# A change to a kernel

A Trainium2 kernel in raw Bass. Each change is traced through the code before it is run; then its result is given, and at the end why.

## The inputs

From the reference program:

~~~python
kernel_name = 'mk_hybrid_d1_jaxref_r8_7b8462'
~~~

The reference program's inputs, by name, type and shape:

~~~text
L0_attn_a_x: float32 [2, 1024, 128]
L0_attn_a_Wq: float32 [128, 1024]
L0_attn_a_Wkv: float32 [128, 128]
L0_attn_a_Wout: float32 [1024, 128]
L0_attn_a_bout: float32 [128]
L0_attn_a_rel_emb: float32 [32, 16]
L0_attn_b_qkv_w: float32 [128, 384]
L0_attn_b_qkv_b: float32 [384]
L0_attn_b_w1_write: float32 [128, 64]
L0_attn_b_w2_write: float32 [128, 64]
L0_attn_b_w1_read: float32 [128, 64]
L0_attn_b_w2_read: float32 [128, 64]
L0_attn_b_kv_geo_w: float32 [128, 256]
L0_attn_b_out_w: float32 [128, 128]
L0_attn_b_out_b: float32 [128]
L0_attn_b_kv_gate: float32 []
L0_attn_b_mem_scale: float32 [16]
L0_attn_b_decay_logits: float32 [16]
L0_ffn_router_w: float32 [128, 8]
L0_ffn_w1: float32 [8, 128, 512]
L0_ffn_b1: float32 [8, 512]
L0_ffn_w2: float32 [8, 512, 128]
L0_ffn_b2: float32 [8, 128]
~~~

## The kernel

This version passes the check below. Parts that the changes do not touch are left out, as marked.

~~~python
import numpy as np
import concourse.bass as bass
from concourse import mybir
from contextlib import ExitStack
F32 = mybir.dt.float32
F32R = mybir.dt.float32r
BF16 = mybir.dt.bfloat16
I32 = mybir.dt.int32
ALU = mybir.AluOpType
ACT = mybir.ActivationFunctionType
AX = mybir.AxisListType
P = 128
BATCH, SEQ, D = 2, 1024, 128
TOK = BATCH * SEQ
TILES = TOK // P
QT = SEQ // P
BANK = 512
BLK = BANK // P
EPS = 1e-5
MASKED = 1e30
A_HEADS, A_DH = 16, 64
# ... lines 22 to 24 left out
B_HEADS, B_DH = 16, 8
GRP = 4
# ... lines 27 to 29 left out
E, F, CAP = 8, 512, TOK // 8
FB = F // P
SLOTS = E * CAP
DW = D + 4
class Chain:
    def __init__(self, eng, sem):
        self.eng, self.sem, self.n = eng, sem, 0
# ... lines 37 to 40 left out
class Phase:
# ... lines 42 to 46 left out
    def sem(self, name):
        sem = self.ctx.enter_context(self.nc.semaphore(f"{self.name}_{name}"))
        self.used.append(sem)
        return sem
    def psum(self, name, shape):
        return self.ctx.enter_context(self.nc.psum_tensor(f"{self.name}_{name}", shape, F32))
    def sb(self, name, shape, dt=F32):
        return self.ctx.enter_context(self.nc.sbuf_tensor(f"{self.name}_{name}", shape, dt))
    def block(self):
        return self.ctx.enter_context(self.nc.Block())
    def __exit__(self, *a):
        out = self.ctx.__exit__(*a)
# ... lines 59 to 67 stand in the diff
        xn_ready, turned, copied = ph.sem("xn_ready"), ph.sem("turned"), ph.sem("copied")
        block = ph.block()
        if beside is not None:
            beside(block)
        @block.vector
# ... lines 73 to 81 stand in the diff
            nc.vector.tensor_scalar(var[:, :], mv[:, :, 1], EPS, None, ALU.add).then_inc(var_ready, 1)
            dve.wait_ge(dev_ready, 1)
            link(nc.vector.reciprocal(rstd[:, :], dev[:, :]))
            for i in range(TILES):
                nc.vector.tensor_scalar(xn[:, i, 0:D], X[:, i, :], mv[:, i, 0:1], rstd[:, i:i + 1],
                                        ALU.subtract, ALU.mult).then_inc(xn_ready, 1)
        @block.scalar
        def _(act):
            act.wait_ge(var_ready, 1)
            nc.scalar.activation(dev[:, :], var[:, :], ACT.Sqrt).then_inc(dev_ready, 1)
            for g in range(TILES // BLK):
                act.wait_ge(turned, g + 1)
                b, at = g // (QT // BLK), 1 + (g % (QT // BLK)) * BANK
                nc.scalar.activation(xnT[:, b, at:at + BANK], bank[g][:, :], ACT.Copy).then_inc(copied, 1)
        @block.tensor
        def _(pe):
            for i in range(TILES):
                pe.wait_ge(xn_ready, i + 1)
                j = i % BLK
# ... lines 101 to 111 stand in the diff
        kept, row = ph.sb("kept", [P, TILES, E]), ph.sb("row", [P, TILES, E])
        m1, m2, m3, m4, m5, found = (ph.sb(n, [P, TILES]) for n in ("m1", "m2", "m3", "m4", "m5", "found"))
        bank = [ph.psum(f"bank{i}", [P, BANK]) for i in range(NC)]
        logit = ph.psum("logit", [P, BANK // E, E])
        count = [ph.psum(f"count{i}", [P, BANK // E, E]) for i in range(2)]
        chain, var_ready, dev_ready = ph.sem("chain"), ph.sem("var_ready"), ph.sem("dev_ready")
        xn_ready, turned, copied, routed = ph.sem("xn_ready"), ph.sem("turned"), ph.sem("copied"), ph.sem("routed")
# ... lines 119 to 125 stand in the diff
        def _(pe):
            def turn(c):
                for j in range(BLK):
                    i = c * BLK + j
                    pe.wait_ge(xn_ready, i + 1)
                    ins = nc.tensor.transpose(bank[c][:, j * P:(j + 1) * P], xn[:, i, 0:D], ident[:, :])
                ins.then_inc(turned, 1)
# ... lines 133 to 138 left out
            def counts(c):
# ... lines 140 to 144 left out
                for i in range(c * BLK):
                    nc.tensor.matmul(out[:, 0:BLK, :], ones_bf[:, :], mask_bf[:, i:i + 1, :].to_broadcast([P, BLK, E]), start=False, stop=False)
                for s in range(1, BLK):
                    ins = nc.tensor.matmul(out[:, s:BLK, :], ones_bf[:, :], mask_bf[:, c * BLK:(c + 1) * BLK - s, :], start=False, stop=s == BLK - 1)
# ... lines 149 to 156 stand in the diff
                    turn(c + 1)
                counts(c)
        @block.scalar
        def _(act):
# ... lines 161 to 164 left out
            def copy(c):
                act.wait_ge(turned, c + 1)
                b, at = c // (QT // BLK), 1 + (c % (QT // BLK)) * BANK
                nc.scalar.activation(xnT[:, b, at:at + BANK], bank[c][:, :], ACT.Copy).then_inc(copied, 1)
# ... lines 169 to 171 left out
            for c in range(1, NC):
                copy(c)
            act.wait_ge(ranked, NC)
            nc.scalar.activation(ex[:, :, :], rank[:, :, :], ACT.Exp).then_inc(exped, 1)
        @block.vector
        def _(dve):
# ... lines 178 to 187 stand in the diff
                link(ins)
                rows = slice(parts[k].start, parts[k].stop)
                nc.vector.tensor_scalar(var[:, rows], mv[:, rows, 1], EPS, None, ALU.add).then_inc(var_ready, 1)
            def inverse(k):
                rows = slice(parts[k].start, parts[k].stop)
                dve.wait_ge(dev_ready, k + 1)
                link(nc.vector.reciprocal(rstd[:, rows], dev[:, rows]))
            def normal(c):
                for i in range(c * BLK, (c + 1) * BLK):
                    nc.vector.tensor_scalar(xn[:, i, 0:D], X[:, i, :], mv[:, i, 0:1], rstd[:, i:i + 1],
                                            ALU.subtract, ALU.mult).then_inc(xn_ready, 1)
            def choose(c):
# ... lines 200 to 206 left out
                link(nc.vector.tensor_tensor(chunk(mask, c), chunk(best, c), wide(chunk(m2, c)), ALU.is_equal))
            def place(c):
                here = count[c % 2][:, 0:BLK, :]
                dve.wait_ge(counted, c + 1)
                nc.vector.scalar_tensor_tensor(chunk(kept, c), here, float(CAP), chunk(mask, c), ALU.is_le, ALU.mult)
                link(nc.vector.tensor_tensor(chunk(row, c), here, chunk(spare_e, c), ALU.subtract))
# ... lines 213 to 229 stand in the diff
            for c in range(1, NC):
                choose(c)
                place(c)
            dve.wait_ge(exped, 1)
            nc.vector.tensor_reduce(m3[:, :], ex[:, :, :], AX.X, ALU.max)
            link(nc.vector.tensor_reduce(m4[:, :], ex[:, :, :], AX.X, ALU.add))
            link(nc.vector.reciprocal(m5[:, :], m4[:, :]))
            nc.vector.tensor_tensor(gate[:, :], m3[:, :], m5[:, :], ALU.mult)
        @block.gpsimd
        def _(pool):
            for i in range(TILES):
                if i % BLK == 0:
# ... lines 242 to 248 stand in the diff
    UNITS = GROUPS * HS
    RING, SLOTS_S = 4, 3
    QAT, RAT, YAT = 2, 5, 3
    scale = -(A_DH ** -0.5)
    OWN = [slice(0, A_DH), slice(A_DH, P)]
    def tile(g):
        return g % QT
# ... lines 256 to 290 left out
    slot, kinds = {}, []
# ... lines 292 to 295 left out
    with Phase(nc, name) as ph:
# ... lines 297 to 312 left out
        summed, scaled, added = (ph.sem(n) for n in ("summed", "scaled", "added"))
        block = ph.block()
# ... lines 315 to 328 left out
        def _(pe):
# ... lines 330 to 359 left out
            def turn(g, i, half):
                dst = open_slot(slot["ab"[half], (g, i)])
                if i == 0:
                    pe.wait_ge(exp_done, (g + 1) * HS)
                for jj in range(BLK):
                    ins = nc.tensor.transpose(dst[:, jj * P:(jj + 1) * P], probs(g)[:, 2 * jj + half, i * P:(i + 1) * P], ident[:, :])
                ins.then_inc(slot_filled, 1)
# ... lines 367 to 384 left out
            def project(g):
                b, s = place(g)
                dst = open_slot(slot["y", g])
                pe.wait_ge(scaled, g + 1)
                if g == 0:
                    pe.wait_ge(biased, 1)
                for jj in range(BLK):
                    ins = nc.tensor.matmul(dst[:, 0:P], OT[g % 2][:, jj * P:(jj + 1) * P], woa[:, s * BLK + jj, :],
                                           start=jj == 0, stop=jj == BLK - 1)
                ins.then_inc(slot_filled, 1)
# ... lines 395 to 417 left out
        def _(dve):
            far_no = {t: i for i, t in enumerate(t for t in range(UNITS) if near_cols(t // HS) < P * steps(t // HS))}
            two_no = {t: i for i, t in enumerate(t for t in range(UNITS) if P * steps(t // HS) > BANK)}
            def row_max(g, j):
# ... lines 422 to 429 left out
                if nk > win:
                    least = m_far[:, j:j + 1]
                    nc.vector.tensor_reduce(least, score[t % 2][:, at:at + nk - win], AX.X, ALU.min).then_inc(far_done, 1)
# ... lines 433 to 435 left out
                nc.vector.tensor_tensor_reduce(out=near, in0=near, in1=bias_near[:, s * HS + j, BANK - win:], scale=1.0, scalar=least,
                                               op0=ALU.add, op1=ALU.min, accum_out=m_all[:, j:j + 1]).then_inc(max_done, 1)
            def move(g, i):
                k, u = step_no[g, i], slot["b", (g, i)]
                dve.wait_ge(slot_filled, u + 1)
                if k >= RING:
                    dve.wait_ge(summed, k - RING + 1)
# ... lines 443 to 448 left out
            def scale_sums(g):
                dve.wait_ge(summed, steps_before[g + 1])
                dve.wait_ge(spread, g + 1)
                if g >= 2:
                    dve.wait_ge(slot_filled, slot["y", g - 2] + 1)
                nc.vector.tensor_tensor(OT[g % 2][:, :], o_ps[:, :], R[g % 2][:, :], ALU.mult).then_inc(scaled, 1)
            def add(g):
                b, s = place(g)
                u = slot["y", g]
                dve.wait_ge(slot_filled, u + 1)
                if g == 0:
                    dve.wait_ge(biased, 1)
                if s:
# ... lines 462 to 467 stand in the diff
                    row_max(g, j)
                if j == 0 and g >= 2:
# ... lines 470 to 478 left out
        def _(act):
            def copy_queries(g):
# ... lines 481 to 484 left out
                nc.scalar.activation(raw[g % 2][:, :], bank[u % SLOTS_S][:, :], ACT.Copy, scale=scale).then_inc(copied, 1)
            def high_queries(g, half):
# ... lines 487 to 490 left out
                nc.scalar.activation(QS[g % 2][half].rearrange("p j q -> p (j q)")[own, :], raw[g % 2][own, :], ACT.Copy).then_inc(high_done, 1)
            def exp(t):
# ... lines 493 to 495 left out
                if j == 0 and g >= 2:
                    act.wait_ge(slot_filled, slot["b", (g - 2, steps(g - 2) - 1)] + 1)
# ... lines 498 to 500 left out
            def move(g, i):
                k, u = step_no[g, i], slot["a", (g, i)]
                act.wait_ge(slot_filled, u + 1)
                if k >= RING:
                    act.wait_ge(summed, k - RING + 1)
                nc.scalar.activation(pts[0][k % RING][:, :], bank[u % SLOTS_S][:, :], ACT.Copy).then_inc(moved_a, 1)
            def spread_rows(g):
# ... lines 508 to 511 left out
                nc.scalar.activation(R[g % 2][:, :], bank[u % SLOTS_S][:, :], ACT.Copy).then_inc(spread, 1)
# ... lines 513 to 532 left out
        def _(pool):
# ... lines 534 to 540 left out
            def widen(g):
                pool.wait_ge(inverted, g + 1)
                pool.wait_ge(queries_ready, 2 * min(g + 2, GROUPS))
                if g >= 2:
                    pool.wait_ge(slot_filled, slot["r", g - 2] + 1)
                nc.gpsimd.tensor_copy(wide[g % 2][:, :].rearrange("p (h d) -> p h d", h=HS),
                                      rinv[g % 2][:, :].unsqueeze(2).to_broadcast([P, HS, A_DH])).then_inc(widened, 1)
            split_queries(0)
            pool.wait_ge(queries_ready, 2)
            copies(pool)
            split_queries(1)
            for g in range(GROUPS):
                widen(g)
# ... lines 554 to 560 stand in the diff
    T_STEPS = tuple((c, kt) for c in range(SEQ // BANK) for kt in range((c + 1) * HALF))
    PER = len(S_STEPS)
    GROUPS = BATCH * NG
    STEPS = GROUPS * PER
    LAG = 10
    VW = V9.shape[-1]
    RING, SLOTS_S = 4, 3
# ... lines 568 to 590 left out
    slot = {}
# ... lines 592 to 599 left out
    with Phase(nc, name) as ph:
# ... lines 601 to 616 left out
        block = ph.block()
# ... lines 618 to 629 left out
        def _(pe):
# ... lines 631 to 682 left out
            def turn(u, blocks):
                dst = open_slot(u)
                for j in range(HALF):
                    ins = nc.tensor.transpose(dst[:, j * P:(j + 1) * P], blocks[:, j, :], ident[:, :])
                ins.then_inc(slot_filled, 1)
# ... lines 688 to 712 left out
        def _(dve):
# ... lines 714 to 743 left out
            def normalize(k):
# ... lines 745 to 754 left out
                nc.vector.tensor_tensor(dst, got[:, :, :, 0:B_DH], r[:, :, :].unsqueeze(3).to_broadcast([P, HALF, GRP, B_DH]),
                                        ALU.mult).then_inc(slot_free, 1)
# ... lines 757 to 768 left out
        def _(act):
# ... lines 770 to 776 left out
            for n in range(0, STEPS + 1):
# ... lines 778 to 780 left out
                if n >= 1 and ends_chunk(n - 1):
                    i = chunks_before[n - 1]
                    act.wait_ge(pv_done, n)
                    if i >= 2:
                        act.wait_ge(slot_filled, slot["out", chunk_ends[i - 2]] + 1)
                    nc.scalar.activation(OT[i % 2][:, :], pv[:, :], ACT.Copy).then_inc(out_ready, 1)
        @block.gpsimd
        def _(pool):
            def query_alone(j):
                b, g = j // QT // NG, j // QT % NG
                at = b * SEQ + j % QT * P
                if j >= RING:
                    last = max(m for m in range((j - RING) // QT * PER, ((j - RING) // QT + 1) * PER) if tile_of(m) == j - RING)
                    pool.wait_ge(slot_filled, slot["s", last, GRP - 1] + 1)
                nc.gpsimd.tensor_tensor(alone[j % RING][:, :, :], QS4[:, g, at:at + P].bitcast(F32).unsqueeze(1).to_broadcast([P, GRP, P]),
                                        hmask.unsqueeze(2).to_broadcast([P, GRP, P]), ALU.mult).then_inc(q_alone, 1)
            made = 0
            for n in range(-LAG, STEPS):
                need = tile_of(min(n + LAG + 1, STEPS - 1)) + 3
# ... lines 800 to 805 stand in the diff
                        pool.wait_ge(exp_done, 2 * n + pair + 1)
# ... lines 807 to 863 stand in the diff
        vp = [ph.psum(f"v{i}", [P, BANK]) for i in range(4)]
        k_done, v_done, high = ph.sem("k_done"), ph.sem("v_done"), ph.sem("high")
        block = ph.block()
        beside(block)
        @block.tensor
        def _(pe):
            for g in range(4):
                b, at = g // 2, 1 + (g % 2) * BANK
                nc.tensor.matmul(kp[g][:, :], wkv[:, 0, :], xnT[:, b, at:at + BANK],
                                 start=True, stop=True).then_inc(k_done, 1)
            for i in range(TILES):
                at = 1 + (i % QT) * P
                ins = nc.tensor.matmul(vp[i // BLK][:, (i % BLK) * P:(i % BLK + 1) * P],
                                       xnT[:, i // QT, at:at + P], wkv[:, 1, :], start=True, stop=True)
                if i % BLK == BLK - 1:
                    ins.then_inc(v_done, 1)
        @block.scalar
        def _(act):
            for g in range(4):
                act.wait_ge(k_done, g + 1)
                nc.scalar.activation(KH[:, g * BANK:(g + 1) * BANK], kp[g][:, :], ACT.Copy).then_inc(high, 1)
            for g in range(4):
                act.wait_ge(v_done, g + 1)
                nc.scalar.activation(Vd[:, g * BLK:(g + 1) * BLK, :].rearrange("p t d -> p (t d)"), vp[g][:, :], ACT.Copy)
        @block.vector
        def _(dve):
            for g in range(4):
# ... lines 891 to 897 stand in the diff
        xeT = [ph.sb(f"xeT{i}", [P, CAP]) for i in range(RING)]
        hT = [ph.sb(f"hT{i}", [P, FB, CAP]) for i in range(RING)]
        ye = [ph.sb(f"ye{i}", [P, 2, D]) for i in range(RING)]
        back = ph.sb("back", [P, TILES, D])
        t_ps = [ph.psum(f"t{i}", [P, BANK])[:, 0:CAP] for i in range(RING)]
        h_ps = [ph.psum(f"h{i}", [P, 2, CAP]) for i in range(2 * RING)]
        y_ps = [ph.psum(f"y{i}", [P, BLK, D])[:, 0:2, :] for i in range(RING)]
        turned, xeT_ready, h_done = ph.sem("turned"), ph.sem("xeT_ready"), ph.sem("h_done")
        relu_act, relu_dve, y_done, ye_ready = ph.sem("relu_act"), ph.sem("relu_dve"), ph.sem("y_done"), ph.sem("ye_ready")
# ... lines 907 to 912 stand in the diff
            for e in range(E):
                pool.wait_ge(ye_ready, e + 1)
                for c in range(2):
                    token = xe[:, 2 * e + c, D:D + 1].bitcast(I32)
                    pool.indirect_dma_start(out=ye_dram[:, :], out_offset=bass.IndirectOffsetOnAxis(ap=token, axis=0),
                                            in_=ye[e % RING][:, c, :], in_offset=None).then_inc(returned[e % RING], 16)
        @block.sync
        def _(sp):
            sp.wait_ge(sent, 16 * TILES)
            for e in range(E):
                sp.dma_start(xe[:, 2 * e:2 * e + 2, :], bass.AP(tensor=xe_dram, offset=e * (CAP * DW),
                                                                ap=[[DW, P], [P * DW, 2], [1, DW]])).then_inc(xe_ready[e], 16)
            for i in range(RING):
                sp.wait_ge(returned[i], 32 * (E // RING))
# ... lines 927 to 932 stand in the diff
                pe.wait_ge(xe_ready[e], 16)
                if e >= RING:
                    pe.wait_ge(xeT_ready, e - RING + 1)
                for c in range(2):
                    ins = nc.tensor.transpose(t_ps[e % RING][:, c * P:(c + 1) * P], xe[:, 2 * e + c, 0:D], ident[:, :])
                ins.then_inc(turned, 1)
            def first(e):
                pe.wait_ge(xeT_ready, e + 1)
                pe.wait_ge(weights[e], 48)
# ... lines 942 to 949 left out
            def second(e):
# ... lines 951 to 958 left out
                ins.then_inc(y_done, 1)
# ... lines 960 to 969 left out
        def _(act):
            def copy(e):
                act.wait_ge(turned, e + 1)
                if e >= RING:
                    act.wait_ge(h_done, 2 * (e - RING) + 2)
                nc.scalar.activation(xeT[e % RING][:, :], t_ps[e % RING][:, :], ACT.Copy).then_inc(xeT_ready, 1)
            def relu(e):
                act.wait_ge(h_done, 2 * e + 1)
                if e >= RING:
                    act.wait_ge(y_done, e - RING + 1)
# ... lines 980 to 991 left out
        def _(dve):
            def relu(e):
                dve.wait_ge(h_done, 2 * e + 2)
                if e >= RING:
                    dve.wait_ge(y_done, e - RING + 1)
# ... lines 997 to 1001 left out
            for e in range(E):
                if e + 1 < E:
                    relu(e + 1)
                dve.wait_ge(y_done, e + 1)
                if e >= RING:
# ... lines 1007 to 1016 stand in the diff
    NB = 6
    with Phase(nc, "geo") as ph:
# ... lines 1019 to 1035 left out
        lines, squared, made = ph.sem("lines"), ph.sem("squared"), ph.sem("made")
        read_ready = ph.sem("read_ready")
        turned, used = ph.sem("turned"), ph.sem("used")
# ... lines 1039 to 1042 left out
        block = ph.block()
# ... lines 1044 to 1047 left out
        def _(pool):
            constants()
            pool.wait_ge(zeroed, len(M))
            for k in range(QK):
                g, t = k // 4, k % 4
                dst = QS4[:, g, t * BANK:(t + 1) * BANK]
                pool.wait_ge(q_ready, 2 * k + 2)
                nc.gpsimd.tensor_tensor(dst, dst.bitcast(F32), q_rest[:, g, t * BANK:(t + 1) * BANK], ALU.add)
        @block.tensor
        def _(pe):
            def project(u):
                if u >= NB:
                    pe.wait_ge(g_moved, u - NB + 1)
                out = bank[u % NB]
                for j in range(2):
                    i, o = 2 * u + j, j * 16 * H
                    b, at = i // QT, (i % QT) * P
                    nc.tensor.matmul(out[:, o:o + 64], xnT[:, b, at:at + P], w_geo[:, 0:64], start=True, stop=True)
                    ins = nc.tensor.matmul(out[:, o + 64:o + 256], xnT[:, b, 1 + at:1 + at + P], w_geo[:, 64:256], start=True, stop=True)
                ins.then_inc(g_done, 1)
# ... lines 1068 to 1113 left out
        def _(act):
            def moved(u):
# ... lines 1116 to 1165 left out
        def _(dve):
            link = Chain(dve, chain)
# ... lines 1168 to 1180 left out
            def norms(b, w, sq):
                n2, part = inv[:, b, w, :, :], T2[:, w * QT:(w + 1) * QT, 0:3, :]
# ... lines 1183 to 1278 left out
def prepare_b(nc, xnT, w_kv, kv_bias, gate, KS4, V9, ident):
# ... lines 1280 to 1282 left out
    with Phase(nc, "prep_b") as ph:
# ... lines 1284 to 1288 left out
        kv_done, gated, biased = ph.sem("kv_done"), ph.sem("gated"), ph.sem("biased")
# ... lines 1290 to 1292 left out
        block = ph.block()
        def copies(i, r):
# ... lines 1295 to 1298 left out
        def _(pe):
            def turn(i):
                pe.wait_ge(rep_done, i + 1)
                if i >= NB:
                    pe.wait_ge(k_moved, i - NB + 1)
                for g in range(NG):
                    ins = nc.tensor.transpose(k_ps[i % NB][:, g * P:(g + 1) * P],
                                              rep[i % NB][:, g, :, :, :].rearrange("p a r d -> p (a r d)"), ident[:, :])
                ins.then_inc(k_done, 1)
# ... lines 1308 to 1347 left out
        def _(pool):
            for i in range(TILES):
                nc.gpsimd.memset(V9[:, i, :, B_DH:], 1.0)
                pool.wait_ge(gated, i + 1)
                flat = geo[i % NB][:, :, :, :].rearrange("p w h d -> p (w h d)")
                nc.gpsimd.tensor_tensor(flat, flat, kv_bias[:, :], ALU.add).then_inc(biased, 1)
# ... lines 1354 to 1397 left out
def build(nc, t, out):
    ctx = ExitStack()
    with ctx:
        def sb(name, shape, dt=F32):
            return ctx.enter_context(nc.sbuf_tensor(name, shape, dt))
        def dram(name, shape):
            return nc.dram_tensor(name, shape, F32, kind="Internal")
        X, xn, xnT = sb("X", [P, TILES, D]), sb("xn", [P, TILES, DW]), sb("xnT", [P, BATCH, SEQ + 1])
        tab = sb("tab", [P, TABLE_W])
        col = {k: tab[:, lo:hi] for k, (lo, hi) in COLS.items()}
        ident = col["ident"]
        upper_bf, ones_bf = sb("upper_bf", [P, P], BF16), sb("ones_bf", [P, P], BF16)
        wkv = sb("wkv", [P, 2, 2, A_DH])
        woa, bouta = sb("woa", [P, A_HEADS * A_DH // P, D]), sb("bouta", [P, D])
        router, b1T = sb("router", [P, E]), sb("b1T", [P, FB, E])
        w_geo, qkvw, geow = sb("w_geo", [P, 4, 4 * B_HEADS]), sb("qkvw", [P, 3 * D]), sb("geow", [P, 2 * D])
        w_kv, w_q = sb("w_kv", [P, BANK]), sb("w_q", [P, B_HEADS // GRP, P])
        kv_bias, q_bias = sb("kv_bias", [P, 2 * D]), sb("q_bias", [P, B_HEADS // GRP])
# ... lines 1416 to 1421 stand in the diff
        def row(a, n, offset=0):
            return bass.AP(tensor=a.tensor, offset=offset, ap=[[0, P], [1, n]])
        attn = ExitStack()
        KH, KL = (attn.enter_context(nc.sbuf_tensor(n, [P, TOK], F32R)) for n in ("KH", "KL"))
        Vd = attn.enter_context(nc.sbuf_tensor("Vd", [P, TILES, P], F32))
        wqa = attn.enter_context(nc.sbuf_tensor("wqa", [P, A_HEADS * A_DH], F32))
        bias_near = attn.enter_context(nc.sbuf_tensor("bias_near", [P, A_HEADS, BANK], F32))
        ph = attn.enter_context(Phase(nc, "setup"))
        rel = ph.sb("rel", [BUCKETS + 1, A_HEADS])
        g_sb = ph.sb("g_sb", [A_HEADS, BIAS_M])
        loaded, g_done, g_ready, zeroed = (ph.sem(n) for n in ("loaded", "g_done", "g_ready", "zeroed"))
        g_stored, zfill, late, small = (ph.sem(n) for n in ("g_stored", "zfill", "late", "small"))
        tables_ready, biased, cleared = ph.sem("tables_ready"), ph.sem("biased"), ph.sem("cleared")
# ... lines 1435 to 1438 left out
        block = first.enter_context(nc.Block())
        @block.sync
        def _(sp):
            sp.dma_start(X[:, :, :], t["x"].rearrange("b (t p) d -> p (b t) d", p=P)).then_inc(loaded, 16)
            sp.dma_start(tab[:, :], t["table"]).then_inc(loaded, 16)
            sp.dma_start(rel[0:BUCKETS, :], t["rel_emb"]).then_inc(loaded, 16)
            for i in range(2):
                sp.dma_start(wkv[:, i, :, :], bass.AP(tensor=t["Wkv"].tensor, offset=i * A_DH, ap=[[2 * A_DH, P], [0, 2], [1, A_DH]])
                             ).then_inc(loaded, 16)
            sp.wait_ge(loaded, 16 * 5)
        @block.tensor
        def _(pe):
            pe.wait_ge(loaded, 16 * 5)
            pe.wait_ge(zeroed, 1)
            lo, hi = COLS["bucket"]
            nc.tensor.matmul(g_ps[0:A_HEADS, 0:BIAS_M], rel[:, :], tab[0:BUCKETS + 1, lo:hi], start=True, stop=True).then_inc(g_done, 1)
        @block.vector
        def _(dve):
            nc.vector.memset(rel[BUCKETS:BUCKETS + 1, :], 1.0).then_inc(zeroed, 1)
            nc.vector.memset(bias_near[:, :, 0:BANK - BIAS_W], 0.0)
            nc.vector.memset(xn[:, :, D + 1:], 0.0)
            dve.wait_ge(g_done, 1)
            nc.vector.tensor_copy(g_sb[:, :], g_ps[0:A_HEADS, 0:BIAS_M]).then_inc(g_ready, 1)
            nc.vector.tensor_copy(upper_bf[:, :], col["upper"])
            nc.vector.tensor_scalar(xn[:, :, D].bitcast(I32), col["spare"], -1.0, None, ALU.add)
            nc.vector.tensor_copy(ones_bf[:, :], col["ones"])
        first.close()
        def fills(block):
            @block.sync
            def _(sp):
                sp.wait_ge(g_ready, 1)
                sp.dma_start(by_dist_dram[:, :], g_sb[:, :]).then_inc(g_stored, 16)
                sp.wait_ge(g_stored, 16)
                sp.dma_start(wqa[:, :], t["Wq"]).then_inc(tables_ready, 16)
                for i in range(2):
                    heads = slice(i * A_HEADS // 2, (i + 1) * A_HEADS // 2)
                    sp.dma_start(bias_dram[:, :].rearrange("(h p) w -> h p w", p=P)[heads],
                                 bass.AP(tensor=by_dist_dram, offset=heads.start * BIAS_M + P - 1,
                                         ap=[[BIAS_M, A_HEADS // 2], [-1, P], [1, BIAS_W]])).then_inc(expanded[i], 16)
        def bias_stored(block):
            @block.sync
            def _(sp):
                for i in range(2):
                    heads = slice(i * A_HEADS // 2, (i + 1) * A_HEADS // 2)
                    sp.wait_ge(expanded[i], 16)
                    sp.dma_start(bias_near[:, heads, BANK - BIAS_W:], bias_dram[:, :].rearrange("(h p) w -> p h w", p=P)[:, heads, :]).then_inc(tables_ready, 16)
        def last_loads(block):
            @block.sync
            def _(sp):
# ... lines 1488 to 1494 left out
                ):
                    sp.dma_start(dst, src).then_inc(late, 16)
                for h in range(ROWS // B_HEADS):
                    sp.dma_start(decay[h * B_HEADS:(h + 1) * B_HEADS, :], t["decay_logits"].rearrange("(h a) -> h a", a=1)).then_inc(small, 16)
# ... lines 1499 to 1503 left out
                for f in range(FB):
                    sp.dma_start(b1T[:, f, :], t["b1"][:, f * P:(f + 1) * P].rearrange("e p -> p e"), allow_slow_non_contiguous=True).then_inc(small, 16)
                sp.wait_ge(cleared, 1)
                for k in range(2):
                    sp.dma_start(bass.AP(tensor=xe_dram[k], offset=0, ap=[[DW, P], [P * DW, TILES], [1, DW]]), xn[:, :, :]).then_inc(zfill, 16)
                    sp.dma_start(bass.AP(tensor=ye_dram[k], offset=0, ap=[[D, P], [P * D, TILES], [1, D]]), xn[:, :, 0:D]).then_inc(zfill, 16)
                sp.wait_ge(zfill, 64)
                sp.wait_ge(late, 16 * LATE)
                sp.wait_ge(small, 16 * (ROWS // B_HEADS + GRP * REP + FB))
        def copies(pool):
            nc.gpsimd.memset(xn[:, :, 0:D], 0.0).then_inc(cleared, 1)
            pool.wait_ge(late, 16 * LATE)
            nc.gpsimd.tensor_tensor(X[:, :, :], X[:, :, :], bouta[:, :].unsqueeze(1).to_broadcast([P, TILES, D]),
                                    ALU.add).then_inc(biased, 1)
            nc.gpsimd.tensor_copy(w_kv[:, 0:2 * D], qkvw[:, D:]).then_inc(cleared, 1)
            nc.gpsimd.tensor_copy(w_kv[:, 2 * D:], geow[:, :]).then_inc(cleared, 1)
            nc.gpsimd.tensor_copy(w_q[:, :, :].rearrange("p g (a r d) -> p (g a) r d", a=GRP, r=REP),
                                  qkvw[:, 0:D].rearrange("p (h d) -> p h d", h=B_HEADS).unsqueeze(2).to_broadcast([P, B_HEADS, REP, B_DH])).then_inc(cleared, 1)
# ... lines 1522 to 1527 left out
            pool.wait_ge(biased, 1)
        layernorm(nc, "a_ln", X, xn, xnT, ident, beside=fills)
        prepare_a(nc, xnT, wkv[:, :, :, :].rearrange("p a b d -> p a (b d)"), KH, KL, Vd, bias_stored)
        def moe(name, k):
            with Phase(nc, name + "_weights") as w:
                w1, w2, b2 = w.sb("w1", [P, E, F]), w.sb("w2", [P, E, FB, D]), w.sb("b2", [P, E, D])
                weights = [w.sem(f"expert{e}") for e in range(E)]
                def loads(block):
                    @block.sync
                    def _(sp):
                        for e in range(E):
                            sp.dma_start(w1[:, e, :], t["w1"][e]).then_inc(weights[e], 16)
# ... lines 1540 to 1553 stand in the diff
            ident_bf, later_bf = (a.enter_context(nc.sbuf_tensor(n, [P, P], BF16)) for n in ("ident_bf", "later_bf"))
            cols = [a.enter_context(nc.sbuf_tensor(f"cols{i}", [P, QT, P], F32)) for i in range(2)]
            QS4 = a.enter_context(nc.sbuf_tensor("QS4", [P, B_HEADS // GRP, TOK], F32R))
            def constants():
                nc.gpsimd.tensor_copy(ones_r[:, :], col["ones"])
                nc.gpsimd.tensor_copy(ident_bf[:, :], ident[:, :])
                nc.gpsimd.tensor_copy(later_bf[:, :], col["window"])
                for c in cols:
                    nc.gpsimd.memset(c[:, :, :], 0.0)
            geometry(nc, xnT, geow[:, :], col["sel"].rearrange("p (g h) -> p g h", g=3), decay, scale_row, kv_gate, gate_b, ident,
                     constants, w_q, q_bias, col["qscale"], QS4)
# ... lines 1565 to 1581 stand in the diff
    nc = bacc.Bacc("TRN2", target_bir_lowering=False, num_devices=1)
    arrays, args = {}, {}
    for name, a in list(inputs.items()) + [("table", tables())]:
# ... lines 1585 to 1595 left out
~~~

## The check

Each version is built for the chip and then run in the instruction-level simulator with its race detector on. The run must end, and the outputs must be finite and agree with the reference within bounds. A version can fail by a data race, a semaphore race, a deadlock, NaN or inf, wrong values, a read of memory that it has not written, or a refusal by the build. The simulator fills memory that was never written with NaN and refuses most reads of bytes that still belong to an earlier tile.

## Change 1, to the kernel above

~~~diff
--- before.py
+++ after.py
@@ -59,9 +59,9 @@
         for sem in self.used:
             self.nc.sync.sem_clear(sem)
         return out
-def layernorm(nc, name, X, xn, xnT, ident, beside=None):
+def layernorm(nc, name, X, xn, xnT, ident, beside=None, made=None):
     with Phase(nc, name) as ph:
-        stats, mv = ph.sb("stats", [P, TILES, 6]), ph.sb("mv", [P, TILES, 2])
+        stats, mv = made if made is not None else ph.sb("stats", [P, TILES, 6]), ph.sb("mv", [P, TILES, 2])
         var, dev, rstd = ph.sb("var", [P, TILES]), ph.sb("dev", [P, TILES]), ph.sb("rstd", [P, TILES])
         bank = [ph.psum(f"bank{i}", [P, BANK]) for i in range(TILES // BLK)]
         chain, var_ready, dev_ready = ph.sem("chain"), ph.sem("var_ready"), ph.sem("dev_ready")
@@ -73,9 +73,10 @@
         def _(dve):
             link = Chain(dve, chain)
             nc.vector.memset(xnT[:, :, 0:1], 0.0)
-            for i in range(TILES):
-                ins = nc.vector.bn_stats(stats[:, i, :], X[:, i, :])
-            link(ins)
+            if made is None:
+                for i in range(TILES):
+                    ins = nc.vector.bn_stats(stats[:, i, :], X[:, i, :])
+                link(ins)
             for i in range(TILES):
                 ins = nc.vector.bn_aggr(mv[:, i, :], stats[:, i, :])
             link(ins)
@@ -101,11 +102,11 @@
                 ins = nc.tensor.transpose(bank[i // BLK][:, j * P:(j + 1) * P], xn[:, i, 0:D], ident[:, :])
                 if j == BLK - 1:
                     ins.then_inc(turned, 1)
-def dispatch(nc, name, X, xn, xnT, ident, router, consts, slot, gate, xe_dram, sent, loads):
+def dispatch(nc, name, X, stats, xn, xnT, ident, router, consts, slot, gate, xe_dram, sent, loads):
     upper, ones_bf, prio, spare_e, spare = consts
     NC = TILES // BLK
     with Phase(nc, name) as ph:
-        stats, mv = ph.sb("stats", [P, TILES, 6]), ph.sb("mv", [P, TILES, 2])
+        mv = ph.sb("mv", [P, TILES, 2])
         var, dev, rstd = ph.sb("var", [P, TILES]), ph.sb("dev", [P, TILES]), ph.sb("rstd", [P, TILES])
         rank, best, ex = (ph.sb(n, [P, TILES, E]) for n in ("rank", "best", "ex"))
         mask, mask_bf = ph.sb("mask", [P, TILES, E]), ph.sb("mask_bf", [P, TILES, E], BF16)
@@ -119,7 +120,7 @@
         masked, counted, placed, ranked, exped = (ph.sem(n) for n in ("masked", "counted", "placed", "ranked", "exped"))
         block = ph.block()
         loads(block)
-        parts = (range(0, BLK), range(BLK, TILES))
+        parts = (range(0, 2 * BLK), range(2 * BLK, TILES))
         def chunk(x, c):
             return x[:, c * BLK:(c + 1) * BLK]
         @block.tensor
@@ -149,8 +150,8 @@
                 ins.then_inc(counted, 1)
             turn(0)
             logits(0)
+            counts(0)
             turn(1)
-            counts(0)
             for c in range(1, NC):
                 logits(c)
                 if c + 1 < NC:
@@ -178,10 +179,6 @@
             link = Chain(dve, chain)
             def wide(x):
                 return x.unsqueeze(2).to_broadcast([P, BLK, E])
-            def statistics(tiles):
-                for i in tiles:
-                    ins = nc.vector.bn_stats(stats[:, i, :], X[:, i, :])
-                link(ins)
             def variance(k):
                 for i in parts[k]:
                     ins = nc.vector.bn_aggr(mv[:, i, :], stats[:, i, :])
@@ -213,17 +210,14 @@
                 link(nc.vector.tensor_tensor(chunk(row, c), chunk(row, c), chunk(kept, c), ALU.mult))
                 link(nc.vector.tensor_reduce(chunk(found, c), chunk(row, c), AX.X, ALU.add))
                 nc.vector.scalar_tensor_tensor(chunk(slot, c), chunk(found, c), -1.0, chunk(spare, c), ALU.add, ALU.add).then_inc(placed, 1)
-            statistics(range(0, BLK))
             variance(0)
             nc.vector.tensor_scalar(xn[:, :, D].bitcast(I32), spare[:, :], -(SLOTS + 1.0), None, ALU.add)
-            statistics(range(BLK, 2 * BLK))
             inverse(0)
             normal(0)
-            statistics(range(2 * BLK, TILES))
             variance(1)
+            normal(1)
+            inverse(1)
             choose(0)
-            inverse(1)
-            normal(1)
             place(0)
             normal(2)
             normal(3)
@@ -242,7 +236,7 @@
                     pool.wait_ge(placed, i // BLK + 1)
                 pool.indirect_dma_start(out=xe_dram[:, :], out_offset=bass.IndirectOffsetOnAxis(ap=slot[:, i:i + 1], axis=0),
                                         in_=xn[:, i, :], in_offset=None).then_inc(sent, 16)
-def attention_a(nc, name, xnT, wq, KH, KL, Vd, bias_near, woa, X, ident, loaded, biased, copies, beside):
+def attention_a(nc, name, xnT, wq, KH, KL, Vd, bias_near, woa, X, stats, ident, loaded, biased, copies, beside):
     HS = 8
     SETS = BATCH * A_HEADS // HS
     GROUPS = SETS * QT
@@ -462,6 +456,9 @@
                     dve.wait_ge(added, g - QT + 1)
                 x = X[:, b * QT + tile(g), :]
                 nc.vector.tensor_tensor(x, x, bank[u % SLOTS_S][:, 0:P], ALU.add).then_inc(added, 1)
+                if s:
+                    dve.wait_ge(added, g + 1)
+                    nc.vector.bn_stats(stats[:, b * QT + tile(g), :], x)
             dve.wait_ge(*loaded)
             for g, j in TICKS:
                 if g < GROUPS:
@@ -554,7 +551,7 @@
                 if g + 2 < GROUPS:
                     pool.wait_ge(widened, g + 1)
                     split_queries(g + 2)
-def attention_b(nc, name, QS4, KS4, V9, O_all, ident, hmask, ones_r, ident_bf, later_bf, cols):
+def attention_b(nc, name, QS4, KS4, V9, O_all, ident, hmask, ones_r, ident_bf, later_bf, cols, bias_out):
     NG = B_HEADS // GRP
     HALF = BANK // P
     S_STEPS = tuple((qt, c) for qt in range(QT) for c in range(1 + qt // HALF))
@@ -800,6 +797,8 @@
                 while made < min(need, GROUPS * QT):
                     query_alone(made)
                     made += 1
+                if n in (0, PER):
+                    bias_out(n // PER)
                 if n >= 0 and on_diagonal(n):
                     c, kt, lo = t_part(n)
                     for pair in range(2):
@@ -807,57 +806,45 @@
                         part = probT[n % 2][:, 2 * pair:2 * pair + 2, lo:lo + P]
                         nc.gpsimd.affine_select(part, part, [[0, 2], [1, P]], ALU.is_ge, 0.0, base=0,
                                                 channel_multiplier=-1).then_inc(masked, 1)
-def project_out(nc, name, O_all, blocks, w_out, bias, X, ident):
+def project_out(nc, name, O_all, w_out, X, stats, ident):
     with Phase(nc, name) as ph:
-        pt = [ph.psum(f"pt{i}", [P, BANK]) for i in range(4)]
-        y_ps = [ph.psum(f"y{i}", [P, BANK]) for i in range(2)]
-        oT = [ph.sb(f"oT{i}", [P, blocks, P]) for i in range(2)]
-        turned, y_done, y_used = ph.sem("turned"), ph.sem("y_done"), ph.sem("y_used")
-        moved_act, biased = ph.sem("moved_act"), ph.sem("biased")
+        NC = TILES // BLK
+        pt = [ph.psum(f"pt{i}", [P, BANK]) for i in range(NC)]
+        y_ps = [ph.psum(f"y{i}", [P, BLK, P]) for i in range(NC)]
+        oT = [ph.sb(f"oT{i}", [P, BANK]) for i in range(NC)]
+        turned, moved, y_done, summed = ph.sem("turned"), ph.sem("moved"), ph.sem("y_done"), ph.sem("summed")
         block = ph.block()
-        per = (blocks + BLK - 1) // BLK
-        def part(c):
-            return range(c * BLK, min(blocks, (c + 1) * BLK))
         @block.tensor
         def _(pe):
-            def turn(i):
-                for c in range(per):
-                    n = i * per + c
-                    if n >= 4:
-                        pe.wait_ge(moved_act, n - 3)
-                    for j in part(c):
-                        ins = nc.tensor.transpose(pt[n % 4][:, (j % BLK) * P:(j % BLK + 1) * P],
-                                                  O_all[:, i, j * P:(j + 1) * P], ident[:, :])
-                    ins.then_inc(turned, 1)
+            def turn(c):
+                for j in range(BLK):
+                    ins = nc.tensor.transpose(pt[c][:, j * P:(j + 1) * P], O_all[:, c * BLK + j, :], ident[:, :])
+                ins.then_inc(turned, 1)
+            def project(c):
+                pe.wait_ge(moved, c + 1)
+                for j in range(BLK):
+                    ins = nc.tensor.matmul(y_ps[c][:, j, :], oT[c][:, j * P:(j + 1) * P], w_out[:, :], start=True, stop=True)
+                ins.then_inc(y_done, 1)
             turn(0)
-            for i in range(TILES):
-                if i + 1 < TILES:
-                    turn(i + 1)
-                pe.wait_ge(moved_act, (i + 1) * per)
-                if i >= 2:
-                    pe.wait_ge(y_used, i - 1)
-                for j in range(blocks):
-                    ins = nc.tensor.matmul(y_ps[i % 2][:, 0:P], oT[i % 2][:, j, :], w_out[:, j, :],
-                                           start=j == 0, stop=j == blocks - 1)
-                ins.then_inc(y_done, 1)
+            turn(1)
+            for c in range(NC):
+                project(c)
+                if c + 2 < NC:
+                    turn(c + 2)
         @block.scalar
         def _(act):
-            for i in range(TILES):
-                if i >= 2:
-                    act.wait_ge(y_done, i - 1)
-                for c in range(per):
-                    act.wait_ge(turned, i * per + c + 1)
-                    w = P * len(part(c))
-                    nc.scalar.activation(oT[i % 2][:, c * BLK:c * BLK + len(part(c)), :].rearrange("p j q -> p (j q)"),
-                                         pt[(i * per + c) % 4][:, 0:w], ACT.Copy).then_inc(moved_act, 1)
+            for c in range(NC):
+                act.wait_ge(turned, c + 1)
+                nc.scalar.activation(oT[c][:, :], pt[c][:, :], ACT.Copy).then_inc(moved, 1)
         @block.vector
         def _(dve):
-            nc.vector.tensor_tensor(X[:, :, :], X[:, :, :], bias[:, :].unsqueeze(1).to_broadcast([P, TILES, D]),
-                                    ALU.add).then_inc(biased, 1)
-            dve.wait_ge(biased, 1)
-            for i in range(TILES):
-                dve.wait_ge(y_done, i + 1)
-                nc.vector.tensor_tensor(X[:, i, :], X[:, i, :], y_ps[i % 2][:, 0:D], ALU.add).then_inc(y_used, 1)
+            for c in range(NC):
+                tiles = slice(c * BLK, (c + 1) * BLK)
+                dve.wait_ge(y_done, c + 1)
+                nc.vector.tensor_tensor(X[:, tiles, :], X[:, tiles, :], y_ps[c][:, :, :], ALU.add).then_inc(summed, 1)
+                dve.wait_ge(summed, c + 1)
+                for i in range(c * BLK, (c + 1) * BLK):
+                    nc.vector.bn_stats(stats[:, i, :], X[:, i, :])
 def prepare_a(nc, xnT, wkv, KH, KL, Vd, beside):
     with Phase(nc, "prep_a") as ph:
         kp = [ph.psum(f"k{i}", [P, BANK]) for i in range(4)]
@@ -891,7 +878,7 @@
                 dve.wait_ge(high, g + 1)
                 nc.vector.tensor_tensor(KL[:, g * BANK:(g + 1) * BANK], kp[g][:, :],
                                         KH[:, g * BANK:(g + 1) * BANK].bitcast(F32), ALU.subtract)
-def experts(nc, name, X, gate, b1T, w1, w2, b2, weights, sent, xe_dram, ye_dram, ident):
+def experts(nc, name, X, stats, gate, b1T, w1, w2, b2, weights, sent, xe_dram, ye_dram, ident, out):
     with Phase(nc, name) as ph:
         RING = 2
         xe = ph.sb("xe", [P, SLOTS // P, DW])
@@ -907,6 +894,7 @@
         xe_ready = [ph.sem(f"xe_ready{e}") for e in range(E)]
         returned = [ph.sem(f"returned{i}") for i in range(RING)]
         fetched = [ph.sem(f"fetched{i}") for i in range(TILES // BLK)]
+        updated, stored = ph.sem("updated"), ph.sem("stored")
         block = ph.block()
         @block.gpsimd
         def _(pool):
@@ -927,6 +915,12 @@
             for i in range(TILES // BLK):
                 sp.dma_start(back[:, i * BLK:(i + 1) * BLK, :], bass.AP(tensor=ye_dram, offset=i * (BLK * P * D),
                                                                        ap=[[D, P], [P * D, BLK], [1, D]])).then_inc(fetched[i], 16)
+            if out is not None:
+                for i in range(TILES // BLK):
+                    tiles = slice(i * BLK, (i + 1) * BLK)
+                    sp.wait_ge(updated, i + 1)
+                    sp.dma_start(out.rearrange("b (t p) d -> p (b t) d", p=P)[:, tiles, :], X[:, tiles, :]).then_inc(stored, 16)
+                sp.wait_ge(stored, 16 * (TILES // BLK))
         @block.tensor
         def _(pe):
             def turn(e):
@@ -1007,10 +1001,15 @@
                     dve.wait_ge(returned[e % RING], 32 * (e // RING))
                 nc.vector.tensor_tensor(ye[e % RING][:, :, :], y_ps[e % RING][:, :, :],
                                         b2[:, e, :].unsqueeze(1).to_broadcast([P, 2, D]), ALU.add).then_inc(ye_ready, 1)
-            for i in range(TILES):
-                if i % BLK == 0:
-                    dve.wait_ge(fetched[i // BLK], 16)
-                nc.vector.scalar_tensor_tensor(X[:, i, :], back[:, i, :], gate[:, i:i + 1], X[:, i, :], ALU.mult, ALU.add)
+            for c in range(TILES // BLK):
+                dve.wait_ge(fetched[c], 16)
+                for i in range(c * BLK, (c + 1) * BLK):
+                    ins = nc.vector.scalar_tensor_tensor(X[:, i, :], back[:, i, :], gate[:, i:i + 1], X[:, i, :], ALU.mult, ALU.add)
+                ins.then_inc(updated, 1)
+                if out is None:
+                    dve.wait_ge(updated, c + 1)
+                    for i in range(c * BLK, (c + 1) * BLK):
+                        nc.vector.bn_stats(stats[:, i, :], X[:, i, :])
 def geometry(nc, xnT, w_geo, sel, decay_logits, scale_row, kv_gate, gate, ident, constants, w_q, q_bias, q_scale, QS4):
     H = B_HEADS
     WT = 2 * QT
@@ -1416,6 +1415,7 @@
         wob, boutb = sb("wob", [P, 1, D]), sb("boutb", [P, D])
         kv_gate, scale_row, decay = sb("kv_gate", [P, 1]), sb("scale_row", [P, B_HEADS]), sb("decay", [P, 1])
         slot, gate = sb("slot", [P, TILES], I32), sb("gate", [P, TILES])
+        stats = sb("stats", [P, TILES, 6])
         bias_dram = dram("bias_by_query_and_key", [A_HEADS * P, BIAS_W])
         by_dist_dram = dram("bias_by_distance", [B_HEADS, BIAS_M])
         xe_dram, ye_dram = ([dram(f"{n}{k}", [SLOTS + TOK, w]) for k in range(2)] for n, w in (("to_experts", DW), ("from_experts", D)))
@@ -1540,14 +1540,14 @@
                             sp.dma_start(w2[:, e, :, :], t["w2"][e].rearrange("(f p) d -> p f d", p=P)).then_inc(weights[e], 16)
                             sp.dma_start(b2[:, e, :], row(t["b2"], D, e * D)).then_inc(weights[e], 16)
                 sent = w.sem("sent")
-                dispatch(nc, name + "_ln", X, xn, xnT, ident, router,
+                dispatch(nc, name + "_ln", X, stats, xn, xnT, ident, router,
                          (upper_bf, ones_bf) + tuple(col[k].rearrange("p (t e) -> p t e", t=TILES) for k in ("prio", "spare_e")) + (col["spare"],),
                          slot, gate, xe_dram[k], sent, loads)
-                experts(nc, name + "_experts", X, gate, b1T, w1, w2, b2, weights, sent, xe_dram[k], ye_dram[k], ident)
+                experts(nc, name + "_experts", X, stats, gate, b1T, w1, w2, b2, weights, sent, xe_dram[k], ye_dram[k], ident, out if k else None)
         with attn:
-            attention_a(nc, "attn_a", xnT, wqa, KH, KL, Vd, bias_near, woa, X, ident, (tables_ready, 16 * 3), biased, copies, last_loads)
+            attention_a(nc, "attn_a", xnT, wqa, KH, KL, Vd, bias_near, woa, X, stats, ident, (tables_ready, 16 * 3), biased, copies, last_loads)
         moe("moe1", 0)
-        layernorm(nc, "b_ln", X, xn, xnT, ident)
+        layernorm(nc, "b_ln", X, xn, xnT, ident, made=stats)
         with ExitStack() as a:
             gate_b = a.enter_context(nc.sbuf_tensor("gate_b", [P, TILES, B_HEADS], F32))
             ones_r = a.enter_context(nc.sbuf_tensor("ones_r", [P, P], F32R))
@@ -1565,17 +1565,13 @@
             KS4 = a.enter_context(nc.sbuf_tensor("KS4", [P, B_HEADS // GRP, TOK], F32R))
             V9 = a.enter_context(nc.sbuf_tensor("V9", [P, TILES, B_HEADS, 32], F32))
             prepare_b(nc, xnT, w_kv, kv_bias, gate_b, KS4, V9, ident)
+            def bias_out(b):
+                mine = X[:, b * QT:(b + 1) * QT, :]
+                nc.gpsimd.tensor_tensor(mine, mine, boutb[:, :].unsqueeze(1).to_broadcast([P, QT, D]), ALU.add)
             O = a.enter_context(nc.sbuf_tensor("Ob", [P, TILES, D], F32))
-            attention_b(nc, "attn_b", QS4, KS4, V9, O, ident, col["hmask"], ones_r, ident_bf, later_bf, cols)
-            project_out(nc, "out_b", O, 1, wob, boutb, X, ident)
+            attention_b(nc, "attn_b", QS4, KS4, V9, O, ident, col["hmask"], ones_r, ident_bf, later_bf, cols, bias_out)
+            project_out(nc, "out_b", O, wob[:, 0, :], X, stats, ident)
         moe("moe2", 1)
-        with Phase(nc, "store") as ph:
-            stored = ph.sem("stored")
-            block = ph.block()
-            @block.sync
-            def _(sp):
-                sp.dma_start(out.rearrange("b (t p) d -> p (b t) d", p=P), X[:, :, :]).then_inc(stored, 16)
-                sp.wait_ge(stored, 16)
 def kernel(**inputs):
     import concourse.bacc as bacc
     from concourse.bass_utils import run_bass_kernel_spmd
~~~

### Trace

1. Hunks in the diff's order.
 - `layernorm` gains `made`. With it, `bn_stats` and its `link` are skipped.
 - `dispatch` takes `stats` as an argument, allocates only `mv`, and changes `parts` to 0..7 and 8..15. PE issues `counts(0)` before `turn(1)`. DVE loses `statistics` and reorders `normal(1)`, `inverse(1)` and `choose(0)`.
 - `attention_a` adds a wait on `added` and a `bn_stats`.
 - `attention_b` gets Pool calls `bias_out(0)` and `bias_out(1)`.
 - `project_out` is rewritten: four `pt` banks, four `y_ps` banks, four `oT`, and semaphores `turned`, `moved`, `y_done`, `summed`.
 - `experts` adds `updated` and `stored`, output DMAs, and `bn_stats` when `out is None`.
 - `build` adds global `stats`, passes it through, and removes the store phase.

2. `stats, mv = made if made is not None else ph.sb(...), ph.sb("mv", ...)`: does the conditional swallow the tuple? The comma binds more loosely than the conditional, so the right side is a pair: (made or new stats, new mv). With `made=stats` the first assigned `ins` is `ins = nc.vector.bn_aggr(...)`, and `link(ins)` follows it. With `made=None` the old path remains. Both calls define `ins` before use.

3. Who writes `stats` before each read?
 - moe1 dispatch reads what `attention_a` wrote.
 - `b_ln` reads what moe1 `experts` wrote, since k=0 gives `out=None`.
 - moe2 dispatch reads what `project_out` wrote.
 Each producer is in an earlier `nc.Block`. The kernel already carries unsignalled work over a block end: `Vd` in `prepare_a` is written by activations with no increment and read in `attention_a`. The Block's code is not printed. That use shows the same kind of dependence, and the producers here are the same engine class. On DVE the final `bn_stats` of one block is followed by whatever the block end does, then by `bn_aggr`.

4. Is every tile's `stats` written in `attention_a`? SETS = 2*16/8 = 4 and GROUPS = 4*8 = 32. The wait `added, g - QT + 1` under `if s` ties g to g-8, so s=1 groups are 8..15 and 24..31, given the left-out `place`. These cover tiles 0..7 for b=0 and b=1, sixteen in all. For g=8 the add brings `added` to 9, `dve.wait_ge(added, g + 1)` waits for 9, then `bn_stats` reads x. For g=31 the wait is for 32. Each add increments once and both the wait and the increment are on DVE, with the increment earlier, so the wait cannot block. The Trainium skill's VectorE page warns that the DRAIN does not make a same-engine read-after-write safe; the semaphore wait supplies the order. Is x final then? `bouta` goes in under `biased`, awaited at g=0, and the s=1 add is the second of two. It is final.

5. Dispatch on DVE:
 - `variance(0)` aggregates tiles 0..7, links, and writes var rows 0..7 with `var_ready` at 1.
 - `inverse(0)` waits `dev_ready` 1 and links rstd rows 0..7.
 - `normal(0)` handles tiles 0..3, then `variance(1)` tiles 8..15 with `var_ready` 2.
 - `normal(1)` comes before `inverse(1)`. Does it read rstd not yet made? Its tiles are 4..7, inside `range(0, 2 * BLK)`, so rstd and mv are ready.
 - `inverse(1)` waits `dev_ready` 2 and makes rows 8..15, before `normal(2)` (8..11) and `normal(3)` (12..15).
 The removed `statistics` links ordered only stats before `bn_aggr`; every remaining result is followed by its own link.

6. Can PE and DVE now wait on each other? PE runs `turn(0)` (`xn_ready` 4, from `normal(0)`), then `logits(0)`, then `counts(0)`, then `turn(1)`. `counts(0)` needs chunk 0's mask from `choose(0)`. `choose(0)` stands behind `inverse(1)`, which needs Act's second Sqrt. The Act lines 169 to 171 are left out, but they precede `for c in range(1, NC): copy(c)`, so no wait for `turned` 2 is printed ahead of that Sqrt. `copy(0)` needs only `turned` 1. `choose(0)` uses only chunk 0 and `place(0)` waits `counted` 1, which PE now gives before `turn(1)`. `turn(1)` needs `xn_ready` 8, given by `normal(1)` earlier. For c=1: `logits(1)`, `turn(2)` with `xn_ready` 12 from `normal(2)` after `place(0)`, then `counts(1)` with `choose(1)`. For c=3 no turn follows. The order has no cycle in the printed lines.

7. Does the reorder make PE write a bank that DVE reads? `logits(1)` writes the one `logit` bank and still comes after `counts(0)`, hence after chunk 0's mask exists. `turn(1)` writes `bank[1]`, while `place(0)` reads `count[0]`. These are different banks. `counts(0)` itself precedes `place(0)` through `counted`.

8. `bias_out`: 16/4 = 4 gives NG, S_STEPS sums 1+qt//4 over 8 tiles to 4+8 = 12, so PER=12 and STEPS=96. The Pool loop from -10 to 95 meets n=0 and n=12 once each, so b is 0 and then 1. The slices are tiles 0..7 and 8..15, each added once. Both operands are SBUF, as GpSimd requires. X is no argument of `attention_b`, and `b_ln` read X in an earlier block. `boutb` was loaded before. Could later Pool cores see stale bytes? The page on GPSIMD warns about consecutive Pool instructions reading another core's partitions, but no later Pool instruction there reads X. The reader is DVE in `project_out`, after the block ends; `constants()` in `geometry` has the same unsignalled form (`cols`, `ones_r`), consumed by `attention_b`.

9. `project_out` PSUM: 4 `pt` of 512 fp32 and 4 `y_ps` of 4*128 = 512 fp32 make 8 banks of 2 KiB, exactly the limit. `oT` takes 4*2048 = 8192 bytes, against 1024 before, but it stands after the much larger `attention_b` phase has closed: that phase's `alone` alone is 4 buffers of 2048 bytes, with `probT` beside it. The global growth is 16*6*4 = 384 bytes; the whole total cannot be formed.

10. `project_out` order: PE `turn(0)`, `turn(1)`, `project(0)` with `moved` 1, `turn(2)`, `project(1)`, `turn(3)`, `project(2)`, `project(3)`. Act copies `pt[c]` at `turned` c+1. No bank is reused. Four matmuls with `start=True` share a `y_ps` bank: does the second destroy the first? The Trainium skill's PSUM page says `first_mm` clears bits and not data; each region has one matmul and no accumulation follows. `y_done` is attached to the last matmul, and matmuls complete in order. DVE adds [P,4,128] to [P,4,128], one PSUM input, then waits `summed` c+1 before `bn_stats`. For c=3 this is tiles 12..15 and value 4.

11. Operands: `wob[:, 0, :]` is [P, D] and is indexed `w_out[:, :]`. The bias once added here is now step 8's, so the sum is unchanged.

12. `experts`: for c=0..3, four updates, `updated` on the last, a self-wait to c+1 when `out` is None, then `bn_stats`. For moe2, SP waits `updated` 1..4 and stores tiles 0..3 to 12..15. SP has issued all four `fetched` loads before the first wait, so DVE is not starved. Can `stored` pass early? Four DMAs share it, but the single wait is for the full 64. DVE does not touch a stored chunk again. The slices cover all sixteen tiles, so removing the store phase loses nothing.

13. Weighing: no fault was met. The riskiest new access is DVE's read of X in `project_out` after Pool's unsignalled `bias_out`, closed by the end of `attention_b`'s block. Next is `normal(1)` before `inverse(1)`, closed by `parts = (range(0, 2 * BLK), ...)`. The residual doubt lies in left-out lines and the 384 bytes. The forecast is a pass.

Verdict before the run: it passes the check (chance of passing: 90 in 100).

### Result

The version passed the check.

## Why change 1 passed

A near version read memory that it had not written, or went out of bounds:

~~~text
RuntimeError: Attempt to read data for sbuf tensor moe1_ln_rstd (id: 78) accessed memory that's potentially conflicting with
  - bias_near (line 1428, 
~~~

From that version to this one:

~~~diff
--- before.py
+++ after.py
@@ -121,5 +121,5 @@
         block = ph.block()
         loads(block)
-        parts = (range(0, BLK), range(BLK, TILES))
+        parts = (range(0, 2 * BLK), range(2 * BLK, TILES))
         def chunk(x, c):
             return x[:, c * BLK:(c + 1) * BLK]
~~~

The change puts `normal(1)` ahead of `inverse(1)` on the Vector queue. `normal(1)` normalises tiles 4 to 7 and reads `rstd[:, i:i + 1]` for them. The only inverse issued before it is `inverse(0)`, which writes `rstd[:, rows]` for `parts[0]`. With `parts = (range(0, 2 * BLK), range(2 * BLK, TILES))` those rows are 0 to 7, so `variance(0)` and `inverse(0)` have made `mv` and `rstd` for both of the first two chunks. `inverse(1)` then makes rows 8 to 15 before `normal(2)` and `normal(3)`.

The near version keeps the new order but has `range(0, BLK)`. There `inverse(0)` makes columns 0 to 3 only, and `normal(1)` reads columns 4 to 7 before `inverse(1)` writes them. The message names a read of `moe1_ln_rstd` over bytes that may still be those of `bias_near`, an attention tensor released before moe1. It does not give the columns; 4 to 7 is the likely place, since the one differing line decides just that.

The deciding rule comes from the message and the task's check: most reads of bytes that have not yet been written under their new tensor are refused, this read of `moe1_ln_rstd` among them. A semaphore chain cannot supply a value whose producer is issued later on the same queue.

The trace in hindsight. The forecast was right. Step 5 decided it, by asking whether `normal(1)` reads `rstd` too early and counting tiles 4 to 7 inside the first part. Step 5's "every remaining result is followed by its own link" is false: `var` carries only `var_ready`, and `dev_ready` returns the order. Step 8's "no later Pool instruction there reads X" is false: `bias_out(1)` reads tiles 8 to 15, disjoint from tiles 0 to 7 of `bias_out(0)`. Step 3's "the same engine class" is false: ScalarE writes `Vd`, VectorE writes `stats`. Steps 3, 8 and 13 rested on the unprinted end of `Block`, steps 4 and 6 on left-out lines. The pass settles the doubts on space and deadlock for the checker, and settles nothing about the chip.

To carry over. When a change reorders per-chunk producers and consumers on one queue, recount which rows each earlier producer call covers and compare them with the rows that the moved consumer reads.
